# A change to a kernel

A Trainium2 kernel in Tile for eight cores. Each change is traced through the code before it is run; then its result is given, and at the end why.

## The inputs

From the reference program:

~~~python
kernel_name = 'mk_seq_preln_d1_jaxref_r4_1f2186'
~~~

The reference program's inputs, by name, type and shape, before any split over the cores:

~~~text
L0_attn_x: bfloat16 [1, 4096, 512]
L0_attn_A_log: bfloat16 [512, 16]
L0_attn_D: bfloat16 [512]
L0_attn_x_proj_w: bfloat16 [160, 512]
L0_attn_dt_proj_w: bfloat16 [512, 128]
L0_attn_dt_proj_b: bfloat16 [512]
L0_ffn_router_logits: bfloat16 [512, 8]
L0_ffn_gating_einsum: bfloat16 [8, 2, 512, 512]
L0_ffn_linear: bfloat16 [8, 512, 512]
L0_ffn_per_expert_scale: bfloat16 [8]
L0_ffn_router_scale: bfloat16 [512]
~~~

## The kernel

This version passes the check below.

~~~python
import concourse.tile as tile
import concourse.bass as bass
from concourse import mybir
F32 = mybir.dt.float32
BF = mybir.dt.bfloat16
OP = mybir.AluOpType
AF = mybir.ActivationFunctionType
AX = mybir.AxisListType
ET = mybir.EngineType
G = [list(range(8))]
MESH = ("core_a", "core_b", "hbm")
CH = [128, 128, 128, 128]
NC = len(CH)
BASE = [8 * sum(CH[:c]) for c in range(NC)]
def input_shard_spec():
    return {
        "L0_attn_A_log": (MESH, None),
        "L0_ffn_gating_einsum": (MESH, None, None, None),
    }
def kernel(tc, ins, outs):
    nc = tc.nc
    x = ins["L0_attn_x"]
    out = outs[0]
    pid = nc.sync.partition_id()
    dld = [nc.dram_tensor(f"dld{c}", [64, 8, n], F32) for c, n in enumerate(CH)]
    bcd = [nc.dram_tensor(f"bcd{c}", [32, 8, n], F32) for c, n in enumerate(CH)]
    rud = [nc.dram_tensor(f"rud{c}", [128, 8, n], BF) for c, n in enumerate(CH)]
    yrd = [nc.dram_tensor(f"yrd{c}", [n, 8, 64], F32) for c, n in enumerate(CH[:-1])]
    ogd = [nc.dram_tensor(f"ogd{c}", [n, 8, 512], BF) for c, n in enumerate(CH)]
    with tc.sbuf_pool(name="w", bufs=1) as W, tc.sbuf_pool(name="sc", bufs=2) as A:
        early_cm = tc.sbuf_pool(name="early", bufs=1)
        E = early_cm.__enter__()
        xb = W.tile([128, NC, 512], BF, name="xb")
        wx = E.tile([128, 512], BF, name="wx")
        wbc = E.tile([32, 512], BF, name="wbc")
        wdt = E.tile([128, 4, 128], BF, name="wdt")
        brow = W.tile([1, 8, 2, 64], BF, name="brow")
        gl = E.tile([128, 8, 512], BF, name="gl")
        dbc = W.tile([128, 512], BF, name="dbc")
        alog = E.tile([8, 128], BF, name="alog")
        rw = E.tile([128, 4, 8], BF, name="rw")
        rs = E.tile([4, 128], BF, name="rs")
        pes = W.tile([128, 8], BF, name="pes")
        def ldx(c):
            n = CH[c]
            nc.sync.dma_start(out=xb[0:n, c, :], in_=x[0, bass.ds(pid * n + BASE[c], n), :])
        nc.scalar.dma_start(out=wx[:], in_=ins["L0_attn_x_proj_w"][0:128, :])
        nc.scalar.dma_start(out=wdt[:], in_=ins["L0_attn_dt_proj_w"].rearrange("(a p) r -> p a r", p=128))
        ldx(0)
        nc.sync.dma_start(out=wbc[:], in_=ins["L0_attn_x_proj_w"][128:160, :])
        for k in range(2):
            nc.sync.dma_start(out=brow[:, :, k, :], in_=ins["L0_attn_dt_proj_b"].rearrange("(o s d) -> o s d", o=1, s=8))
        nc.sync.dma_start(out=gl[:], in_=ins["L0_ffn_gating_einsum"][0].rearrange("g (a p) f -> p (g a) f", p=128))
        nc.sync.dma_start(out=alog[:], in_=ins["L0_attn_A_log"].rearrange("(j d) n -> j (d n)", j=8))
        nc.sync.dma_start(out=dbc[:], in_=ins["L0_attn_D"][:].partition_broadcast(128))
        for c in range(1, NC):
            ldx(c)
        nc.sync.dma_start(out=rw[:], in_=ins["L0_ffn_router_logits"].rearrange("(a p) e -> p a e", p=128))
        nc.sync.dma_start(out=rs[:], in_=ins["L0_ffn_router_scale"].rearrange("(a p) -> a p", p=128))
        nc.sync.dma_start(out=pes[:], in_=ins["L0_ffn_per_expert_scale"][:].partition_broadcast(128))
        nhalf = W.tile([128, 1], F32, name="nhalf")
        idb = W.tile([128, 128], BF, name="idb")
        idf = W.tile([128, 128], F32, name="idf")
        seld = W.tile([128, 8, 128], BF, name="seld")
        idd = W.tile([128, 2, 128], BF, name="idd")
        sel32 = W.tile([128, 4, 32], F32, name="sel32")
        ones = W.tile([1, 128], BF, name="ones")
        nc.vector.memset(nhalf[:], -0.5)
        nc.vector.memset(ones[:], 1.0)
        kw = dict(allow_small_or_imprecise_dtypes=True)
        it = E.tile([128, 128], F32, name="it")
        nc.gpsimd.iota(it[:], pattern=[[-1, 128]], base=0, channel_multiplier=1, **kw)
        nc.vector.tensor_scalar(idf[:], it[:], 0.0, None, OP.is_equal)
        nc.vector.tensor_copy(idb[:], idf[:])
        it2 = E.tile([128, 2, 2, 64], F32, name="it2")
        nc.gpsimd.iota(it2[:], pattern=[[-64, 2], [0, 2], [-1, 64]], base=0, channel_multiplier=1, **kw)
        nc.vector.tensor_scalar(idd[:], it2[:].rearrange("p a b c -> p a (b c)"), 0.0, None, OP.is_equal)
        def consts():
            t1 = E.tile([128, 1024], BF, name="t1")
            it3 = E.tile([128, 8, 8, 16], BF, name="it3")
            nc.gpsimd.iota(it3[:], pattern=[[-8, 8], [-1, 8], [0, 16]], base=0, channel_multiplier=1, **kw)
            i3 = it3[:].rearrange("p a b c -> p (a b c)")
            nc.vector.tensor_scalar(t1[:], i3, 0.0, None, OP.is_equal)
            nc.vector.scalar_tensor_tensor(seld[:].rearrange("p a b -> p (a b)"), i3, 64.0, t1[:], OP.is_equal, OP.add)
            it5 = E.tile([128, 4, 32], F32, name="it5")
            t2 = E.tile([128, 128], F32, name="t2")
            nc.gpsimd.iota(it5[:], pattern=[[128, 4], [-16, 32]], base=0, channel_multiplier=1, **kw)
            i5 = it5[:].rearrange("p a b -> p (a b)")
            nc.vector.tensor_scalar(t2[:], i5, 0.0, None, OP.is_ge)
            nc.vector.scalar_tensor_tensor(sel32[:].rearrange("p a b -> p (a b)"), i5, 15.0, t2[:], OP.is_le, OP.mult)
        wxT = W.tile([128, 4, 128], BF, name="wxT")
        wbcT = W.tile([128, 4, 32], BF, name="wbcT")
        wdtT = W.tile([128, 8, 2, 64], BF, name="wdtT")
        asc = W.tile([128, 8], F32, name="asc")
        rwf = W.tile([128, 4, 8], F32, name="rwf")
        wg = W.tile([128, 8, 4, 1024], BF, name="wg")
        hlast = W.tile([128, 8], F32, name="hlast")
        yrl = W.tile([128, 8, 64], F32, name="yrl")
        shared = [d[:] for d in dld + bcd + rud + yrd + ogd] + [wg[:].rearrange("p r a h -> p (r a h)"), yrl[:].rearrange("p a b -> p (a b)")]
        cc_cm = tc.collective(replica_groups=G, shared_outs=shared, sems=5 * NC + 4)
        cc = cc_cm.__enter__()
        sems = list(cc.sems)
        def exchange(dst, src, **kw):
            sem = sems.pop()
            inc = cc.remote_dma_broadcast_einops(dst, src, remote_sem=sem, **kw)
            cc.wait_inc(sem, inc, acquire=[dst])
        A2A = dict(rearrange="R P S F -> S P R F")
        AG = dict(repeat="R p f -> S p R f")
        with tc.psum_pool(name="qps", bufs=1) as Q:
            def bank(tag, shape, dt=F32):
                return Q.tile(shape, dt, name=tag, bufs=2)
            xds, recus, BCs = {}, {}, {}
            def prologue(c):
                n = CH[c]
                st = A.tile([128, 6], F32, name="st")
                mv = A.tile([128, 2], F32, name="mv")
                rstd = A.tile([128, 1], F32, name="rstd")
                xc = xb[0:n, c, :]
                nc.vector.bn_stats(st[0:n], xc)
                nc.vector.bn_aggr(mv[0:n], st[0:n])
                nc.vector.tensor_scalar(rstd[0:n], mv[0:n, 1:2], 1e-5, None, OP.add)
                nc.gpsimd.tensor_tensor(rstd[0:n], rstd[0:n], nhalf[0:n], OP.pow)
                yield
                u = A.tile([128, 512], F32, name="u", bufs=1)
                uh = A.tile([128, 512], BF, name="uh", bufs=1)
                ul = A.tile([128, 512], BF, name="ul", bufs=1)
                nc.vector.tensor_scalar(u[0:n], xc, mv[0:n, 0:1], rstd[0:n], OP.subtract, OP.mult)
                nc.scalar.copy(uh[0:n], u[0:n])
                nc.vector.tensor_sub(ul[0:n], u[0:n], uh[0:n])
                xd = A.tile([128, 512], F32, name="xd")
                nc.gpsimd.tensor_mul(xd[0:n], u[0:n], dbc[0:n])
                nc.gpsimd.tensor_add(xd[0:n], xd[0:n], xc)
                xds[c] = xd
                yield
                uT = A.tile([128, 4, 2, n], BF, name="uT", bufs=1)
                for k, src in enumerate((uh, ul)):
                    tp = bank("gp", [128, 4, n], BF)
                    for a in range(4):
                        nc.tensor.transpose(tp[:, a, :], src[0:n, a * 128:(a + 1) * 128], idb[0:n, 0:n])
                    if k:
                        nc.vector.tensor_copy(uT[:, :, k, :], tp[:])
                    else:
                        nc.scalar.copy(uT[:, :, k, :], tp[:])
                yield
                ps_r = bank("up", [128, n])
                ps_b = bank("up", [32, n])
                for dst, w in ((ps_r, wxT), (ps_b, wbcT)):
                    for k in range(2):
                        for a in range(4):
                            nc.tensor.matmul(dst[:], w[:, a, :], uT[:, a, k, :], start=(a + k == 0), stop=(a + k == 4))
                drh = A.tile([128, n], BF, name="drh", bufs=1)
                drl = A.tile([128, n], BF, name="drl", bufs=1)
                nc.scalar.copy(drh[:], ps_r[:])
                nc.vector.tensor_sub(drl[:], ps_r[:], drh[:])
                paybc = A.tile([32, n], F32, name="paybc", bufs=1)
                nc.scalar.copy(paybc[:], ps_b[:])
                yield
                sp = A.tile([128, 8, n], F32, name="sp", bufs=1)
                payu = A.tile([128, 8, n], BF, name="payu", bufs=1)
                for hf in range(2):
                    ps = bank("gp", [128, 4, n])
                    for i in range(4):
                        s = 4 * hf + i
                        nc.tensor.matmul(ps[:, i, :], brow[:, s].rearrange("p a b -> p (a b)"), ones[:, 0:n], start=True, stop=False)
                        lw = wdtT[:, s].rearrange("p a b -> p (a b)")
                        nc.tensor.matmul(ps[:, i, :], lw, drh[:], start=False, stop=False)
                        nc.tensor.matmul(ps[:, i, :], lw, drl[:], start=False, stop=True)
                    nc.scalar.activation(sp[:, 4 * hf:4 * hf + 4, :], ps[:], AF.Softplus)
                for hf in range(2):
                    pu = bank("up", [128, 4, n])
                    for i in range(4):
                        s = 4 * hf + i
                        for k in range(2):
                            nc.tensor.matmul(pu[:, i, :], idd[:, s % 2, :], uT[:, s // 2, k, :], start=(k == 0), stop=(k == 1))
                    sl = slice(4 * hf, 4 * hf + 4)
                    nc.vector.tensor_mul(payu[0:64, sl, :], sp[0:64, sl, :], pu[0:64])
                    nc.vector.tensor_mul(sp[64:128, sl, :], sp[64:128, sl, :], pu[64:128])
                exchange(dld[c][:], sp[0:64], **A2A)
                yield
                nc.scalar.copy(payu[64:128], sp[64:128])
                nc.vector.tensor_sub(payu[64:128], sp[64:128], payu[64:128])
                exchange(bcd[c][:], paybc[:], **AG)
                exchange(rud[c][:], payu[:], **A2A)
                yield
            def ldbc(c):
                T = 8 * CH[c]
                r = []
                recus[c] = A.tile([128, 8, CH[c]], BF, name="recu")
                nc.sync.dma_start(out=recus[c][:], in_=rud[c][:])
                for k in range(2):
                    t = A.tile([128, T], F32, name="Bq" if k == 0 else "Cq")
                    nc.sync.dma_start(out=t[:], in_=bcd[c][16 * k:16 * k + 16].rearrange("p r t -> p (r t)").unsqueeze(0).broadcast_to([8, 16, T]))
                    r.append(t)
                BCs[c] = r
            def wprep():
                tp = bank("gp", [128, 4, 128], BF)
                for a in range(4):
                    nc.tensor.transpose(tp[:, a, :], wx[:, a * 128:(a + 1) * 128], idb[:])
                nc.scalar.copy(wxT[:], tp[:])
                tp = bank("gp", [128, 4, 128], BF)
                for a in range(4):
                    nc.tensor.transpose(tp[:, a, :], wdt[:, a, :], idb[:])
                for k in range(2):
                    nc.vector.tensor_copy(wdtT[:, :, k, :], tp[:].rearrange("p a (s d) -> p (a s) d", s=2))
                tp = bank("up", [128, 4, 32], BF)
                for a in range(4):
                    nc.tensor.transpose(tp[:, a, :], wbc[:, a * 128:(a + 1) * 128], idb[0:32, 0:32])
                nc.scalar.copy(wbcT[:], tp[:])
            def wprep2():
                sm = bank("up", [128, 64], BF)
                nc.tensor.transpose(sm[:, 0:8], alog[:], idb[0:8, 0:8])
                nc.tensor.transpose(sm[:, 32:36], rs[:], idb[0:4, 0:4])
                nc.scalar.activation(asc[:], sm[:, 0:8], AF.Exp)
                nc.vector.tensor_scalar(asc[:], asc[:], -1.0, None, OP.mult)
                rsT = E.tile([128, 4], F32, name="rsT")
                nc.vector.tensor_scalar(rsT[:], sm[:, 32:36], float(512.0 ** -0.5), None, OP.mult)
                for a in range(4):
                    nc.vector.tensor_scalar(rwf[:, a, :], rw[:, a, :], rsT[:, a:a + 1], None, OP.mult)
            wgT = E.tile([128, 4, 1024], BF, name="wgT")
            def wgate(a):
                tpu = Q.tile([128, 2, 512], BF, name="du")
                for m in range(8):
                    nc.tensor.transpose(tpu[:, m // 4, (m % 4) * 128:(m % 4 + 1) * 128], gl[:, m, a * 128:(a + 1) * 128], idb[:])
                nc.vector.tensor_copy(wgT[:, a, :], tpu[:].rearrange("p a b -> p (a b)"))
            def wsend(a):
                exchange(wg[:, :, a, :], wgT[:, a, :], **AG)
            steps = [(c, j) for c in range(NC) for j in range(8)]
            X, Y, DU, yps, yrs = {}, {}, {}, {}, {}
            def ld(s):
                if s >= len(steps):
                    return
                c, j = steps[s]
                T = 8 * CH[c]
                if j == 0:
                    ldbc(c)
                X[s] = A.tile([128, T], F32, name="X", bufs=5)
                nc.sync.dma_start(out=X[s][:], in_=dld[c][8 * j:8 * j + 8].rearrange("p r t -> p (r t)").unsqueeze(1).broadcast_to([8, 16, T]))
            def duB(s):
                if s >= len(steps):
                    return
                c, j = steps[s]
                n = CH[c]
                DU[s] = Q.tile([128, 8 * n], F32, name="du")
                for g in range(2):
                    nc.tensor.matmul(DU[s][:, g * 4 * n:(g + 1) * 4 * n], seld[:, j, :], recus[c][:, 4 * g:4 * g + 4, :], start=True, stop=True)
            def ex(s):
                if s >= len(steps):
                    return
                c, j = steps[s]
                nc.scalar.activation(X[s][:], X[s][:], AF.Exp, scale=asc[:, j:j + 1])
            def db(s):
                if s >= len(steps):
                    return
                c, j = steps[s]
                Y[s] = A.tile([128, 8 * CH[c]], F32, name="Y", bufs=3)
                nc.vector.tensor_mul(Y[s][:], DU[s][:], BCs[c][0][:])
            def sc(s):
                c, j = steps[s]
                T = 8 * CH[c]
                nc.vector.tensor_tensor_scan(Y[s][:], X[s][:], Y[s][:], 0.0 if c == 0 else hlast[:, j:j + 1], OP.mult, OP.add)
                if c < NC - 1:
                    nc.scalar.copy(hlast[:, j:j + 1], Y[s][:, T - 1:T])
            def pm(s):
                c, j = steps[s]
                nc.gpsimd.tensor_mul(X[s][:], Y[s][:], BCs[c][1][:])
            def ns(s):
                if s < 0:
                    return
                c, j = steps[s]
                n = CH[c]
                if j == 0:
                    yps[c] = Q.tile([128, 2, 2 * n], F32, name="y")
                for g in range(4):
                    nc.tensor.matmul(yps[c][32 * g:32 * g + 32, j // 4, :], sel32[:, j % 4, :], X[s][:, g * 2 * n:(g + 1) * 2 * n],
                                     start=(j % 4 == 0), stop=(j % 4 == 3), tile_position=(0, 32 * g), skip_group_check=True)
            M = {}
            def post(c):
                n = CH[c]
                ysb = A.tile([128, 2, 2 * n], F32, name="u2T", bufs=1)
                nc.scalar.copy(ysb[:], yps[c][:])
                yT = bank("gp", [128, 2, 2, 128])
                for jh in range(2):
                    for tb in range(2):
                        nc.tensor.transpose(yT[0:n, jh, tb, :], ysb[:, jh, tb * n:(tb + 1) * n], idf[:])
                yt = A.tile([128, 8, 64], F32, name="yt", bufs=1)
                for jh in range(2):
                    nc.scalar.copy(yt[0:n, :, jh * 32:(jh + 1) * 32].rearrange("p (g t) c -> p t g c", t=2),
                                   yT[0:n, jh].rearrange("p t (g c) -> p t g c", g=4))
                if c < NC - 1:
                    yr = A.tile([128, 8, 64], F32, name="yr", bufs=1)
                    exchange(yrd[c][:], yt[0:n], **A2A)
                    nc.sync.dma_start(out=yr[0:n], in_=yrd[c][:])
                else:
                    yr = yrl
                    exchange(yr[0:n], yt[0:n], **A2A)
                yield
                yield
                x1 = A.tile([128, 512], F32, name="x1")
                st = A.tile([128, 6], F32, name="st")
                mv = A.tile([128, 2], F32, name="mv")
                rstd = A.tile([128, 1], F32, name="rstd")
                r2 = A.tile([128, 1], F32, name="r2")
                nc.vector.tensor_add(x1[0:n], yr[0:n].rearrange("p a b -> p (a b)"), xds[c][0:n])
                nc.vector.bn_stats(st[0:n], x1[0:n])
                nc.vector.bn_aggr(mv[0:n], st[0:n])
                nc.vector.tensor_scalar(rstd[0:n], mv[0:n, 1:2], 1e-5, None, OP.add)
                nc.gpsimd.tensor_tensor(rstd[0:n], rstd[0:n], nhalf[0:n], OP.pow)
                yield
                u2 = A.tile([128, 512], F32, name="u", bufs=1)
                nc.vector.tensor_scalar(u2[0:n], x1[0:n], mv[0:n, 0:1], rstd[0:n], OP.subtract, OP.mult)
                nc.vector.tensor_mul(r2[0:n], mv[0:n, 1:2], rstd[0:n])
                nc.vector.tensor_mul(r2[0:n], r2[0:n], rstd[0:n])
                nc.vector.tensor_scalar(r2[0:n], r2[0:n], 1e-6, None, OP.add)
                nc.gpsimd.tensor_tensor(r2[0:n], r2[0:n], nhalf[0:n], OP.pow)
                tps = bank("gp", [128, 4, n])
                for a in range(4):
                    nc.tensor.transpose(tps[:, a, :], u2[0:n, a * 128:(a + 1) * 128], idf[0:n, 0:n])
                u2T = A.tile([128, 4, n], F32, name="u2T", bufs=1)
                u2b = A.tile([128, 4, n], BF, name="u2b")
                nc.scalar.copy(u2T[:], tps[:])
                nc.scalar.copy(u2b[:], tps[:])
                yield
                lps = bank("up", [128, 8])
                for a in range(4):
                    nc.tensor.matmul(lps[0:n], u2T[:, a, :], rwf[:, a, :], start=(a == 0), stop=(a == 3))
                lg = A.tile([128, 16], F32, name="lg")
                mx = A.tile([128, 8], F32, name="mx")
                nm = A.tile([128, 1], F32, name="nm")
                rep = A.tile([128, 16], F32, name="rep")
                exx = A.tile([128, 8], F32, name="exx")
                wt = A.tile([128, 8], F32, name="wt")
                sm = A.tile([128, 1], F32, name="sm")
                nc.vector.memset(lg[0:n, 8:16], -3e38)
                nc.vector.tensor_scalar(lg[0:n, 0:8], lps[0:n], r2[0:n], None, OP.mult)
                nc.vector.max(mx[0:n], lg[0:n, 0:8])
                nc.vector.tensor_scalar(nm[0:n], mx[0:n, 0:1], -1.0, None, OP.mult)
                nc.vector.memset(mx[0:n, 2:8], -3e38)
                nc.vector.match_replace(rep[0:n], mx[0:n], lg[0:n], 3e38)
                nc.scalar.activation(exx[0:n], lg[0:n, 0:8], AF.Exp, bias=nm[0:n])
                nc.vector.tensor_tensor(wt[0:n], rep[0:n, 0:8], lg[0:n, 0:8], OP.not_equal)
                nc.vector.tensor_mul(wt[0:n], wt[0:n], exx[0:n])
                nc.vector.reduce_sum(sm[0:n], wt[0:n], axis=AX.X)
                nc.vector.reciprocal(sm[0:n], sm[0:n])
                nc.vector.scalar_tensor_tensor(wt[0:n], wt[0:n], sm[0:n], pes[0:n], OP.mult, OP.mult)
                wtp = bank("up", [8, n])
                nc.tensor.transpose(wtp[:], wt[0:n], idf[0:n, 0:n])
                wT = A.tile([8, n], BF, name="wT", bufs=1)
                nc.vector.tensor_copy(wT[:], wtp[:])
                wb = A.tile([128, 8, n], BF, name="wb", bufs=1)
                for hf in range(2):
                    wbp = bank("up", [128, 4, n])
                    for i in range(4):
                        e = 4 * hf + i
                        nc.tensor.matmul(wbp[:, i, :], idb[0:8, e:e + 1].broadcast_to([8, 128]), wT[:], start=True, stop=True)
                    nc.scalar.copy(wb[:, 4 * hf:4 * hf + 4, :], wbp[:])
                M[c] = dict(x1=x1, u2b=u2b, wb=wb)
                experts.extend((c, e) for e in range(8))
                yield
            experts, GU, ACT_ = [], {}, {}
            def uw(k):
                c, e = k
                m = M[c]
                n = CH[c]
                t = A.tile([128, 4, n], BF, name="u2w", bufs=3)
                nc.gpsimd.tensor_mul(t[:], m["u2b"][:], m["wb"][:, e:e + 1, :].broadcast_to([128, 4, n]))
                m[e] = t
            def gu(k):
                c, e = k
                m = M[c]
                n = CH[c]
                gp = bank("gp", [128, 4, n])
                up = bank("up", [128, 4, n])
                for kk, (dst, src) in enumerate(((gp, m["u2b"]), (up, m[e]))):
                    for h in range(4):
                        for a in range(4):
                            o = kk * 512 + h * 128
                            nc.tensor.matmul(dst[:, h, :], wg[:, e, a, o:o + 128], src[:, a, :], start=(a == 0), stop=(a == 3))
                GU[k] = (gp, up)
            def act(k):
                c, e = k
                n = CH[c]
                gp, up = GU.pop(k)
                ge = A.tile([128, 4, n], BF, name="ge")
                ub = A.tile([128, 4, n], BF, name="ub")
                nc.scalar.activation(ge[:], gp[:], AF.Gelu_apprx_tanh)
                nc.scalar.copy(ub[:], up[:])
                ACT_[k] = (ge, ub)
            def mul(k):
                c, e = k
                n = CH[c]
                ge, ub = ACT_.pop(k)
                ac = A.tile([128, 4, n], BF, name="ac")
                nc.vector.tensor_mul(ac[:], ub[:], ge[:])
                ACT_[k] = ac
            def dn(k):
                c, e = k
                n = CH[c]
                ac = ACT_.pop(k)
                if e == 0:
                    M[c]["acc"] = Q.tile([128, 512], F32, name="acc")
                acc = M[c]["acc"]
                for h in range(4):
                    nc.tensor.matmul(acc[0:n], ac[:, h, :], lin[:, e, h, :], start=(e == 0 and h == 0), stop=(e == 7 and h == 3), skip_group_check=True)
                if e == 7:
                    ob = A.tile([128, 512], BF, name="ob", bufs=1)
                    nc.vector.tensor_add(ob[0:n], acc[0:n], M[c]["x1"][0:n])
                    exchange(ogd[c][:], ob[0:n], **AG)
                    nc.sync.dma_start(out=out[0, BASE[c]:BASE[c] + 8 * n, :].rearrange("(r p) f -> p r f", p=n), in_=ogd[c][:])
            p0 = prologue(0)
            next(p0)
            next(p0)
            wprep()
            for _ in p0:
                pass
            consts()
            wprep2()
            for a in range(4):
                wgate(a)
            for a in range(4):
                wsend(a)
            early_cm.__exit__(None, None, None)
            lin_cm = tc.sbuf_pool(name="lin", bufs=1, reuse_waits="tile")
            L = lin_cm.__enter__()
            lin = L.tile([128, 8, 4, 512], BF, name="lin")
            for s in range(3):
                ld(s)
            for e in range(8):
                nc.scalar.dma_start(out=lin[:, e], in_=ins["L0_ffn_linear"][e].rearrange("(a p) f -> p a f", p=128))
            man = tc.manual_schedule(engines={ET.PE, ET.Activation, ET.DVE, ET.Pool, ET.SP})
            man.__enter__()
            tasks = []
            def run_tasks():
                for t in list(tasks):
                    if next(t, "end") == "end":
                        tasks.remove(t)
            ex(0)
            duB(0)
            db(0)
            NS = len(steps)
            pend, cur, s = [], [], 0
            while True:
                scanning = s < NS
                if not scanning and not (tasks or experts or cur or pend):
                    break
                even = s % 2 == 0
                if even:
                    pend, cur = cur, experts[:2]
                    del experts[:2]
                    if scanning:
                        ex(s + 1)
                        ex(s + 2)
                    for k in pend:
                        mul(k)
                    if pend:
                        dn(pend[0])
                    for k in cur:
                        uw(k)
                if not even and len(cur) > 1:
                    gu(cur[1])
                if not even and len(pend) > 1:
                    dn(pend[1])
                if scanning:
                    duB(s + 1)
                    ns(s - 1)
                    sc(s)
                    pm(s)
                    db(s + 1)
                elif s == NS:
                    ns(s - 1)
                if even and cur:
                    gu(cur[0])
                if not even:
                    for k in cur:
                        act(k)
                if s % 8 == 0 and 8 <= s <= NS:
                    tasks.append(post(s // 8 - 1))
                if s % 8 == 0 and s // 8 + 1 < NC and scanning:
                    tasks.append(prologue(s // 8 + 1))
                run_tasks()
                ld(s + 3)
                s += 1
            man.__exit__(None, None, None)
            cc_cm.__exit__(None, None, None)
            lin_cm.__exit__(None, None, None)
~~~

## The check

Each version is built for the chip and then run in the instruction-level simulator with its race detector on. The run must end, and the outputs must be finite and agree with the reference within bounds. A version can fail by a data race, a semaphore race, a deadlock, NaN or inf, wrong values, a read of memory that it has not written, or a refusal by the build. The simulator fills memory that was never written with NaN and refuses most reads of bytes that still belong to an earlier tile. Tile gives a tile its slot at its first write; tiles of one tag take their slots in the order in which the code first writes them, while other ready work may be reordered; a deadlock over slots is found when the kernel is built.

## Change 1, to the kernel above

~~~diff
--- before.py
+++ after.py
@@ -34,7 +34,7 @@
         wx = E.tile([128, 512], BF, name="wx")
         wbc = E.tile([32, 512], BF, name="wbc")
         wdt = E.tile([128, 4, 128], BF, name="wdt")
-        brow = W.tile([1, 8, 2, 64], BF, name="brow")
+        bt = W.tile([8, 2, 64], BF, name="bt")
         gl = E.tile([128, 8, 512], BF, name="gl")
         dbc = W.tile([128, 512], BF, name="dbc")
         alog = E.tile([8, 128], BF, name="alog")
@@ -49,7 +49,7 @@
         ldx(0)
         nc.sync.dma_start(out=wbc[:], in_=ins["L0_attn_x_proj_w"][128:160, :])
         for k in range(2):
-            nc.sync.dma_start(out=brow[:, :, k, :], in_=ins["L0_attn_dt_proj_b"].rearrange("(o s d) -> o s d", o=1, s=8))
+            nc.sync.dma_start(out=bt[:, k, :], in_=ins["L0_attn_dt_proj_b"].rearrange("(s d) -> s d", s=8))
         nc.sync.dma_start(out=gl[:], in_=ins["L0_ffn_gating_einsum"][0].rearrange("g (a p) f -> p (g a) f", p=128))
         nc.sync.dma_start(out=alog[:], in_=ins["L0_attn_A_log"].rearrange("(j d) n -> j (d n)", j=8))
         nc.sync.dma_start(out=dbc[:], in_=ins["L0_attn_D"][:].partition_broadcast(128))
@@ -64,9 +64,7 @@
         seld = W.tile([128, 8, 128], BF, name="seld")
         idd = W.tile([128, 2, 128], BF, name="idd")
         sel32 = W.tile([128, 4, 32], F32, name="sel32")
-        ones = W.tile([1, 128], BF, name="ones")
         nc.vector.memset(nhalf[:], -0.5)
-        nc.vector.memset(ones[:], 1.0)
         kw = dict(allow_small_or_imprecise_dtypes=True)
         it = E.tile([128, 128], F32, name="it")
         nc.gpsimd.iota(it[:], pattern=[[-1, 128]], base=0, channel_multiplier=1, **kw)
@@ -95,8 +93,9 @@
         rwf = W.tile([128, 4, 8], F32, name="rwf")
         wg = W.tile([128, 8, 4, 1024], BF, name="wg")
         hlast = W.tile([128, 8], F32, name="hlast")
+        recu0 = W.tile([128, 8, CH[0]], BF, name="recu0")
         yrl = W.tile([128, 8, 64], F32, name="yrl")
-        shared = [d[:] for d in dld + bcd + rud + yrd + ogd] + [wg[:].rearrange("p r a h -> p (r a h)"), yrl[:].rearrange("p a b -> p (a b)")]
+        shared = [d[:] for d in dld + bcd + rud + yrd + ogd] + [wg[:].rearrange("p r a h -> p (r a h)"), recu0[:].rearrange("p a b -> p (a b)"), yrl[:].rearrange("p a b -> p (a b)")]
         cc_cm = tc.collective(replica_groups=G, shared_outs=shared, sems=5 * NC + 4)
         cc = cc_cm.__enter__()
         sems = list(cc.sems)
@@ -120,28 +119,27 @@
                 nc.vector.bn_aggr(mv[0:n], st[0:n])
                 nc.vector.tensor_scalar(rstd[0:n], mv[0:n, 1:2], 1e-5, None, OP.add)
                 nc.gpsimd.tensor_tensor(rstd[0:n], rstd[0:n], nhalf[0:n], OP.pow)
-                yield
+                yield 1
                 u = A.tile([128, 512], F32, name="u", bufs=1)
                 uh = A.tile([128, 512], BF, name="uh", bufs=1)
                 ul = A.tile([128, 512], BF, name="ul", bufs=1)
                 nc.vector.tensor_scalar(u[0:n], xc, mv[0:n, 0:1], rstd[0:n], OP.subtract, OP.mult)
                 nc.scalar.copy(uh[0:n], u[0:n])
+                yield 1
                 nc.vector.tensor_sub(ul[0:n], u[0:n], uh[0:n])
-                xd = A.tile([128, 512], F32, name="xd")
-                nc.gpsimd.tensor_mul(xd[0:n], u[0:n], dbc[0:n])
-                nc.gpsimd.tensor_add(xd[0:n], xd[0:n], xc)
-                xds[c] = xd
-                yield
                 uT = A.tile([128, 4, 2, n], BF, name="uT", bufs=1)
                 for k, src in enumerate((uh, ul)):
                     tp = bank("gp", [128, 4, n], BF)
                     for a in range(4):
                         nc.tensor.transpose(tp[:, a, :], src[0:n, a * 128:(a + 1) * 128], idb[0:n, 0:n])
-                    if k:
-                        nc.vector.tensor_copy(uT[:, :, k, :], tp[:])
-                    else:
-                        nc.scalar.copy(uT[:, :, k, :], tp[:])
-                yield
+                    nc.scalar.copy(uT[:, :, k, :], tp[:])
+                    if k == 0:
+                        yield 1
+                xd = A.tile([128, 512], F32, name="xd")
+                nc.gpsimd.tensor_mul(xd[0:n], u[0:n], dbc[0:n])
+                nc.gpsimd.tensor_add(xd[0:n], xd[0:n], xc)
+                xds[c] = xd
+                yield 1
                 ps_r = bank("up", [128, n])
                 ps_b = bank("up", [32, n])
                 for dst, w in ((ps_r, wxT), (ps_b, wbcT)):
@@ -154,18 +152,20 @@
                 nc.vector.tensor_sub(drl[:], ps_r[:], drh[:])
                 paybc = A.tile([32, n], F32, name="paybc", bufs=1)
                 nc.scalar.copy(paybc[:], ps_b[:])
-                yield
+                exchange(bcd[c][:], paybc[:], **AG)
+                yield "exp"
                 sp = A.tile([128, 8, n], F32, name="sp", bufs=1)
                 payu = A.tile([128, 8, n], BF, name="payu", bufs=1)
                 for hf in range(2):
                     ps = bank("gp", [128, 4, n])
                     for i in range(4):
                         s = 4 * hf + i
-                        nc.tensor.matmul(ps[:, i, :], brow[:, s].rearrange("p a b -> p (a b)"), ones[:, 0:n], start=True, stop=False)
+                        nc.tensor.matmul(ps[:, i, :], bt[:].rearrange("p a b -> p (a b)"), idb[0:8, s:s + 1].broadcast_to([8, n]), start=True, stop=False)
                         lw = wdtT[:, s].rearrange("p a b -> p (a b)")
                         nc.tensor.matmul(ps[:, i, :], lw, drh[:], start=False, stop=False)
                         nc.tensor.matmul(ps[:, i, :], lw, drl[:], start=False, stop=True)
                     nc.scalar.activation(sp[:, 4 * hf:4 * hf + 4, :], ps[:], AF.Softplus)
+                yield 1
                 for hf in range(2):
                     pu = bank("up", [128, 4, n])
                     for i in range(4):
@@ -175,18 +175,27 @@
                     sl = slice(4 * hf, 4 * hf + 4)
                     nc.vector.tensor_mul(payu[0:64, sl, :], sp[0:64, sl, :], pu[0:64])
                     nc.vector.tensor_mul(sp[64:128, sl, :], sp[64:128, sl, :], pu[64:128])
-                exchange(dld[c][:], sp[0:64], **A2A)
-                yield
-                nc.scalar.copy(payu[64:128], sp[64:128])
-                nc.vector.tensor_sub(payu[64:128], sp[64:128], payu[64:128])
-                exchange(bcd[c][:], paybc[:], **AG)
-                exchange(rud[c][:], payu[:], **A2A)
-                yield
+                    nc.scalar.copy(payu[64:128, sl, :], sp[64:128, sl, :])
+                    if hf == 0:
+                        exchange(dld[c][:], sp[0:64], **A2A)
+                yield 1
+                for hf in range(2):
+                    sl = slice(4 * hf, 4 * hf + 4)
+                    nc.vector.tensor_sub(payu[64:128, sl, :], sp[64:128, sl, :], payu[64:128, sl, :])
+                if c == 0:
+                    exchange(recu0[:], payu[:], **A2A)
+                else:
+                    exchange(rud[c][:], payu[:], **A2A)
+                yield 4
+                ldbc(c)
             def ldbc(c):
                 T = 8 * CH[c]
                 r = []
-                recus[c] = A.tile([128, 8, CH[c]], BF, name="recu")
-                nc.sync.dma_start(out=recus[c][:], in_=rud[c][:])
+                if c == 0:
+                    recus[c] = recu0
+                else:
+                    recus[c] = A.tile([128, 8, CH[c]], BF, name="recu")
+                    nc.sync.dma_start(out=recus[c][:], in_=rud[c][:])
                 for k in range(2):
                     t = A.tile([128, T], F32, name="Bq" if k == 0 else "Cq")
                     nc.sync.dma_start(out=t[:], in_=bcd[c][16 * k:16 * k + 16].rearrange("p r t -> p (r t)").unsqueeze(0).broadcast_to([8, 16, T]))
@@ -231,8 +240,6 @@
                     return
                 c, j = steps[s]
                 T = 8 * CH[c]
-                if j == 0:
-                    ldbc(c)
                 X[s] = A.tile([128, T], F32, name="X", bufs=5)
                 nc.sync.dma_start(out=X[s][:], in_=dld[c][8 * j:8 * j + 8].rearrange("p r t -> p (r t)").unsqueeze(1).broadcast_to([8, 16, T]))
             def duB(s):
@@ -258,6 +265,11 @@
                 c, j = steps[s]
                 T = 8 * CH[c]
                 nc.vector.tensor_tensor_scan(Y[s][:], X[s][:], Y[s][:], 0.0 if c == 0 else hlast[:, j:j + 1], OP.mult, OP.add)
+            def hl(s):
+                if s < 0:
+                    return
+                c, j = steps[s]
+                T = 8 * CH[c]
                 if c < NC - 1:
                     nc.scalar.copy(hlast[:, j:j + 1], Y[s][:, T - 1:T])
             def pm(s):
@@ -278,6 +290,7 @@
                 n = CH[c]
                 ysb = A.tile([128, 2, 2 * n], F32, name="u2T", bufs=1)
                 nc.scalar.copy(ysb[:], yps[c][:])
+                yield 1
                 yT = bank("gp", [128, 2, 2, 128])
                 for jh in range(2):
                     for tb in range(2):
@@ -289,12 +302,12 @@
                 if c < NC - 1:
                     yr = A.tile([128, 8, 64], F32, name="yr", bufs=1)
                     exchange(yrd[c][:], yt[0:n], **A2A)
+                    yield 3
                     nc.sync.dma_start(out=yr[0:n], in_=yrd[c][:])
                 else:
                     yr = yrl
                     exchange(yr[0:n], yt[0:n], **A2A)
-                yield
-                yield
+                yield 2
                 x1 = A.tile([128, 512], F32, name="x1")
                 st = A.tile([128, 6], F32, name="st")
                 mv = A.tile([128, 2], F32, name="mv")
@@ -305,8 +318,8 @@
                 nc.vector.bn_aggr(mv[0:n], st[0:n])
                 nc.vector.tensor_scalar(rstd[0:n], mv[0:n, 1:2], 1e-5, None, OP.add)
                 nc.gpsimd.tensor_tensor(rstd[0:n], rstd[0:n], nhalf[0:n], OP.pow)
-                yield
-                u2 = A.tile([128, 512], F32, name="u", bufs=1)
+                yield 1
+                u2 = A.tile([128, 512], F32, name="u2", bufs=1)
                 nc.vector.tensor_scalar(u2[0:n], x1[0:n], mv[0:n, 0:1], rstd[0:n], OP.subtract, OP.mult)
                 nc.vector.tensor_mul(r2[0:n], mv[0:n, 1:2], rstd[0:n])
                 nc.vector.tensor_mul(r2[0:n], r2[0:n], rstd[0:n])
@@ -319,7 +332,7 @@
                 u2b = A.tile([128, 4, n], BF, name="u2b")
                 nc.scalar.copy(u2T[:], tps[:])
                 nc.scalar.copy(u2b[:], tps[:])
-                yield
+                yield "exp"
                 lps = bank("up", [128, 8])
                 for a in range(4):
                     nc.tensor.matmul(lps[0:n], u2T[:, a, :], rwf[:, a, :], start=(a == 0), stop=(a == 3))
@@ -337,6 +350,7 @@
                 nc.vector.memset(mx[0:n, 2:8], -3e38)
                 nc.vector.match_replace(rep[0:n], mx[0:n], lg[0:n], 3e38)
                 nc.scalar.activation(exx[0:n], lg[0:n, 0:8], AF.Exp, bias=nm[0:n])
+                yield 1
                 nc.vector.tensor_tensor(wt[0:n], rep[0:n, 0:8], lg[0:n, 0:8], OP.not_equal)
                 nc.vector.tensor_mul(wt[0:n], wt[0:n], exx[0:n])
                 nc.vector.reduce_sum(sm[0:n], wt[0:n], axis=AX.X)
@@ -346,6 +360,7 @@
                 nc.tensor.transpose(wtp[:], wt[0:n], idf[0:n, 0:n])
                 wT = A.tile([8, n], BF, name="wT", bufs=1)
                 nc.vector.tensor_copy(wT[:], wtp[:])
+                yield 1
                 wb = A.tile([128, 8, n], BF, name="wb", bufs=1)
                 for hf in range(2):
                     wbp = bank("up", [128, 4, n])
@@ -355,13 +370,12 @@
                     nc.scalar.copy(wb[:, 4 * hf:4 * hf + 4, :], wbp[:])
                 M[c] = dict(x1=x1, u2b=u2b, wb=wb)
                 experts.extend((c, e) for e in range(8))
-                yield
             experts, GU, ACT_ = [], {}, {}
             def uw(k):
                 c, e = k
                 m = M[c]
                 n = CH[c]
-                t = A.tile([128, 4, n], BF, name="u2w", bufs=3)
+                t = A.tile([128, 4, n], BF, name="u2w", bufs=2)
                 nc.gpsimd.tensor_mul(t[:], m["u2b"][:], m["wb"][:, e:e + 1, :].broadcast_to([128, 4, n]))
                 m[e] = t
             def gu(k):
@@ -402,9 +416,14 @@
                 for h in range(4):
                     nc.tensor.matmul(acc[0:n], ac[:, h, :], lin[:, e, h, :], start=(e == 0 and h == 0), stop=(e == 7 and h == 3), skip_group_check=True)
                 if e == 7:
+                    tasks.append(fin(c))
+            def fin(c):
+                    n = CH[c]
+                    acc = M[c]["acc"]
                     ob = A.tile([128, 512], BF, name="ob", bufs=1)
                     nc.vector.tensor_add(ob[0:n], acc[0:n], M[c]["x1"][0:n])
                     exchange(ogd[c][:], ob[0:n], **AG)
+                    yield 4
                     nc.sync.dma_start(out=out[0, BASE[c]:BASE[c] + 8 * n, :].rearrange("(r p) f -> p r f", p=n), in_=ogd[c][:])
             p0 = prologue(0)
             next(p0)
@@ -416,69 +435,107 @@
             wprep2()
             for a in range(4):
                 wgate(a)
-            for a in range(4):
-                wsend(a)
-            early_cm.__exit__(None, None, None)
-            lin_cm = tc.sbuf_pool(name="lin", bufs=1, reuse_waits="tile")
-            L = lin_cm.__enter__()
-            lin = L.tile([128, 8, 4, 512], BF, name="lin")
             for s in range(3):
                 ld(s)
-            for e in range(8):
-                nc.scalar.dma_start(out=lin[:, e], in_=ins["L0_ffn_linear"][e].rearrange("(a p) f -> p a f", p=128))
             man = tc.manual_schedule(engines={ET.PE, ET.Activation, ET.DVE, ET.Pool, ET.SP})
             man.__enter__()
-            tasks = []
-            def run_tasks():
+            tasks, idle = [], {}
+            def point(exp=False):
                 for t in list(tasks):
-                    if next(t, "end") == "end":
+                    w = idle.get(id(t), 0)
+                    if w == "exp":
+                        if not exp:
+                            continue
+                    elif w > 1:
+                        idle[id(t)] = w - 1
+                        continue
+                    w = next(t, "end")
+                    if w == "end":
                         tasks.remove(t)
+                    else:
+                        idle[id(t)] = w
             ex(0)
             duB(0)
             db(0)
             NS = len(steps)
-            pend, cur, s = [], [], 0
-            while True:
-                scanning = s < NS
-                if not scanning and not (tasks or experts or cur or pend):
-                    break
+            pend, cur = [], []
+            for s in range(NS):
                 even = s % 2 == 0
+                if s % 8 == 0 and s >= 8:
+                    tasks.append(post(s // 8 - 1))
+                if s % 8 == (1 if s >= 8 else 0) and s // 8 + 1 < NC:
+                    tasks.append(prologue(s // 8 + 1))
                 if even:
                     pend, cur = cur, experts[:2]
                     del experts[:2]
-                    if scanning:
-                        ex(s + 1)
-                        ex(s + 2)
-                    for k in pend:
-                        mul(k)
+                    for k in cur:
+                        if k[1] not in M[k[0]]:
+                            uw(k)
+                    ex(s + 1)
                     if pend:
                         dn(pend[0])
-                    for k in cur:
+                elif len(cur) > 1:
+                    gu(cur[1])
+                point()
+                if not even and cur:
+                    act(cur[0])
+                duB(s + 1)
+                ns(s - 1)
+                sc(s)
+                if even and len(pend) > 1:
+                    mul(pend[1])
+                hl(s - 1)
+                pm(s)
+                if even:
+                    ex(s + 2)
+                point(even)
+                db(s + 1)
+                if even:
+                    if cur:
+                        gu(cur[0])
+                else:
+                    if len(pend) > 1:
+                        dn(pend[1])
+                    if len(cur) > 1:
+                        act(cur[1])
+                    if cur:
+                        mul(cur[0])
+                point()
+                if 1 <= s <= 4:
+                    wsend(s - 1)
+                if s == 5:
+                    early_cm.__exit__(None, None, None)
+                    lin_cm = tc.sbuf_pool(name="lin", bufs=1, reuse_waits="tile")
+                    L = lin_cm.__enter__()
+                    lin = L.tile([128, 8, 4, 512], BF, name="lin")
+                if 5 <= s <= 12:
+                    e = s - 5
+                    nc.sync.dma_start(out=lin[:, e], in_=ins["L0_ffn_linear"][e].rearrange("(a p) f -> p a f", p=128))
+                ld(s + 3)
+            hl(NS - 1)
+            ns(NS - 1)
+            tasks.append(post(NC - 1))
+            if len(pend) > 1 and NS % 2:
+                dn(pend[1])
+            if len(cur) > 1:
+                mul(cur[1])
+            prev = cur
+            while experts or prev or tasks:
+                if experts:
+                    k = experts.pop(0)
+                    if k[1] not in M[k[0]]:
                         uw(k)
-                if not even and len(cur) > 1:
-                    gu(cur[1])
-                if not even and len(pend) > 1:
-                    dn(pend[1])
-                if scanning:
-                    duB(s + 1)
-                    ns(s - 1)
-                    sc(s)
-                    pm(s)
-                    db(s + 1)
-                elif s == NS:
-                    ns(s - 1)
-                if even and cur:
-                    gu(cur[0])
-                if not even:
-                    for k in cur:
-                        act(k)
-                if s % 8 == 0 and 8 <= s <= NS:
-                    tasks.append(post(s // 8 - 1))
-                if s % 8 == 0 and s // 8 + 1 < NC and scanning:
-                    tasks.append(prologue(s // 8 + 1))
-                run_tasks()
-                ld(s + 3)
-                s += 1
+                    gu(k)
+                    if experts:
+                        uw(experts[0])
+                    act(k)
+                    mul(k)
+                    prev.append(k)
+                    if len(prev) > 1:
+                        dn(prev.pop(0))
+                elif prev:
+                    dn(prev.pop(0))
+                point(True)
             man.__exit__(None, None, None)
             cc_cm.__exit__(None, None, None)
             lin_cm.__exit__(None, None, None)
~~~

### Trace

1. Hunks in order.
- `brow`/`ones` give way to `bt` [8,2,64], with two DMAs into it.
- `recu0` [128,8,128] BF is added to W and to `shared`.
- `prologue` gains counted yields. The `uT` copies go to ScalarE, `xd` moves, `bcd` is sent earlier, the bias matmul changes, `payu` is split by half, chunk 0 is sent to `recu0`, and `ldbc` is called at the end.
- `ld` loses `ldbc`. `hl` is split out of `sc`.
- `post` gains yields, and tag `u2` replaces the shared `u`. `u2w` goes from 3 to 2 buffers.
- `fin` becomes a task.
- The main loop gets `point`, three times a step. `wsend`, the exit of E and the `lin` loads move into the loop. The tail is a loop of its own.

2. Bias. `bt[:].rearrange(...)` is [8,128] and the moving operand is `idb[0:8, s:s+1].broadcast_to([8, n])`. The product is the sum over p of bt[p,m]·I[p,s], which is row s of the bias on every column. Both operands start at partition 0 in SBUF, and both DMAs fill all 8 rows for k=0 and k=1. The new form is legal and equal to the old one.

3. Semaphores. Each chunk uses bcd, dld, rud or recu0, yrd or yrl, and ogd: 5·4 = 20, plus 4 `wsend`, which is 24 = `5 * NC + 4`. `sems.pop()` never repeats one. `recu0` is acquired by its `wait_inc`, and `recus[0] = recu0` is set in `ldbc(0)` before `duB(0)`.

4. Space in bytes per partition.
- W: xb 4096, dbc 1024, pes and nhalf 64, idb 256, idf 512, seld 2048, idd 512, sel32 512, wxT 1024, wbcT 256, wdtT 2048, asc 32, rwf 128, wg 65536, hlast 32, recu0 2048, yrl 2048, bt 256. Sum 82432.
- A: four stat tags 256, u 2048, uh and ul 2048, xd 4096, uT 2048, drh and drl 512, paybc 512, sp 4096, payu 2048, recu 4096, Bq and Cq 16384, X 20480, Y 12288, u2T, yt and yr 6144, x1 4096, u2 2048, u2b 2048, router smalls 576, wT 256, wb 2048, u2w 2048, ge, ub and ac 6144, ob 1024. Sum 97344.
- lin: 32768, larger than E.
- Total 212544, against about 208 KiB, of which about 212,800 can be used. It fits by about 300; the Trainium skill on SBUF gives about 208 KiB usable.

5. Does a scan operand come too late? `ex(s+1)` runs at even s and `ex(s+2)` later in the same step, so X[s] is ready before `sc(s)`. `hl(s-1)` follows `sc(s)`; `hlast` column 0 is written at s=1 and read at s=8. Y has 3 slots: `db(s+1)` needs Y[s-2], last read by `hl(s-2)` at step s-1. X has 5: `ld(s+3)` needs X[s-2], last read by `ns(s-2)` at s-1. DU has 1: `duB(s+1)` follows `db(s)` of the previous step. All these close.

6. Does `prologue` deliver in time? For c=1, appended at s=0, `dld` goes out at the third point of s=2 and `ldbc(1)` at the second point of s=4; `ld(8)` is at s=5 and `duB(8)` at s=7. For c=2, appended at s=9, `dld` goes out at s=12, before `ld(16)` at s=13; `ldbc(2)` runs at s=14, before `duB(16)` at s=15. A leftover `idle` entry at generator end is 1, so a reused id does not delay a task.

7. `post` against `ns`. At s=8 `tasks.append(post(0))` comes first, and the first `point()` runs `nc.scalar.copy(ysb[:], yps[c][:])`. `ns(s - 1)`, here `ns(7)`, stands after that point. Is j=7 in the copied sum? No: in code order the copy precedes the matmul of j=7, whose 8 channels are still the zeros that j=4 to 6 gave those rows. Tile orders the later matmul after the read, so there is no race, but 8 of each core's 64 channels lose y in chunks 0 to 2. That would give finite wrong values, if the run gets that far.

8. PSUM slots, tags `gp` and `up`, 2 each. With `manual_schedule` over PE and Activation, the printed order is taken as the order of each engine. `gu(cur[0])` at even s takes one slot of each tag; `gu(cur[1])` at the next odd s takes the second. Then comes `point()`, and only then `act(cur[0])`, which frees the first. Can a task want a slot at that odd first point?

9. Chunk 0's `post`: s=8 p1 copy, p2 yT (yield 3), s=9 p2 the `yr` DMA (yield 2), s=10 p1 x1, p2 tps ("exp"), s=12 p2 lps, p3 wtp, s=13 p1 `wb`, then `experts.extend`. At s=13 `cur` is empty, so this passes. Expert pairs follow: s=14 (0,1), s=16 (2,3), s=18 (4,5), s=20 (6,7).

10. Chunk 1's `post`, appended at s=16: p1 copy, p2 yT, s=17 p2 DMA, s=18 p1 x1, p2 tps, "exp" passed at s=20 p2 (lps), p3 `wtp`, s=21 p1 the `wb` part. At s=20 `gu` of expert 6 holds one `up` slot from before p3. At s=21 `gu(cur[1])` of expert 7 writes its `up` tile into the other.

11. Then at s=21 p1 `wbp = bank("up", [128, 4, n])` is first written by PE. Both `up` slots are held, by experts 6 and 7. The release needs `act(cur[0])`, whose `nc.scalar.copy(ub[:], up[:])` stands after this `point()`. Before it on ScalarE stands `nc.scalar.copy(wb[:, 4 * hf:4 * hf + 4, :], wbp[:])`, which waits for the very matmul that waits for the slot. `manual_schedule` keeps ScalarE's printed order, so `act(6)` cannot overtake. The cycle is PE `wbp` → release by `act(6)` → ScalarE copy of `wb` → PE `wbp`. Emptying order among free slots does not matter, because none is free.

12. Other places, briefly. `early_cm.__exit__` at s=5 follows all four `wsend`; with `reuse_waits="tile"` the `lin` loads still wait for the users of the bytes they take. `lin` is first read by `dn` at s=16, after the last load at s=12. `u2w` with 2 buffers: `uw` at even s reuses slots read by the previous pair's `gu`, which closes. In the tail `gu(k)` and `act(k)` sit in one trip before `point(True)`.

13. Two faults stand: the early read of `yps` (step 7) and the slot cycle at s=21 (step 11). The cycle follows from fixed engine order and is met while the kernel is built, before any value exists. The forecast is a deadlock over the `up` slots, ahead of the wrong values.

Verdict before the run: it deadlocks (chance of passing: 3 in 100).

### Result

The version deadlocked.

~~~text
concourse.bass_interp.DeadlockException: Deadlock detected!
Tile up_1555 (needed by I-1556, InstMatmult from kernel.py::369) is waiting for a slot of tag 'up' (without tag= or offset=, a tile's tag is its name) of pool 'qps' (bufs=2); all of that tag's slots are held by up_1450, up_1521.
Tile X_1663 (needed by I-1664, InstDMACopy from kernel.py::244) is waiting for a slot of tag 'X' (without tag= or offset=, a tile's tag is its name) of pool 'sc' (bufs=5); all of that tag's slots are held by X_1192, X_1312, X_1374, X_1518, X_1597.
If the tiles on a line above must be live at the same time, raise bufs= for their tag or give some of them another tag.
Core 0, ins I-1557, InstMatmult from kernel.py::369 deadlocked waiting for instruction I-1556, InstMatmult from kernel.py::369 to start in instruction I-1557
Core 0, ins I-1558, InstMatmult from kernel.py::369 deadlocked waiting for instruction I-1556, InstMatmult from kernel.py::369 to start in instruction I-1558
Core 0, ins I-1560, InstTensorCopy from kernel.py::370 deadlocked waiting for instruction I-1557, InstMatmult from kernel.py::369 to complete in instruction I-1560
Core 0, ins I-1560, InstTensorCopy from kernel.py::370 deadlocked waiting for instruction I-1559, InstMatmult from kernel.py::369 to complete in instruction I-1560
Core 0, ins I-1560, InstTensorCopy from kernel.py::370 deadlocked waiting for instruction I-1558, InstMatmult 
~~~

## Trying a fix

Step 11 found it: up_1555 is `wbp` at s=21, needed by I-1556, while up_1450 and up_1521 belong to experts 6 and 7. The wait of X_1663 follows, since `ns(20)` stands behind it on PE. Step 7's early read of `yps` is mended too.

~~~diff
--- before.py
+++ after.py
@@ -477,9 +477,9 @@
                 elif len(cur) > 1:
                     gu(cur[1])
-                point()
                 if not even and cur:
                     act(cur[0])
+                ns(s - 1)
+                point()
                 duB(s + 1)
-                ns(s - 1)
                 sc(s)
                 if even and len(pend) > 1:
~~~

`act(cur[0])` now precedes the tasks at odd steps, so one `gp` and one `up` slot come free without them. `ns(7)` precedes the copy of `yps[0]`, so j=7 is in the sum. Task points, `xd` reuse and space stay as they were; `ns(s - 1)` needs `pm(s - 1)`, which stands in the step before. In the tail `ac` waits for a later `dn`, without a cycle. The risk left is an unseen race. Chance of passing: 82 in 100.

The patched version passed the check.

The run confirms that the build now orders all instructions and the outputs agree with the reference; the patched version was not run on a chip. Moving `act(cur[0])` cures the slot cycle. At odd steps it gives up starting the tasks' ScalarE work ahead of that `act`, and at all steps their PE work ahead of `ns(s - 1)`. No run tested moving `act(cur[0])` alone, so step 7's wrong values rest on the code.

## Why change 1 failed

The rule is the code's own: `up` has two slots, and between the second `gu` and the first `act` both are held. A task there must not put ScalarE work that waits for such a slot ahead of that `act`, because each engine keeps its printed order. In the passing kernel `run_tasks()` stood at the end of a step, after `act` for both experts at odd s, so at most one slot was held there. It also stood after `ns(s - 1)`, which kept the sum in `yps` whole.

On a chip. The build stops while the instructions are being ordered, so no program exists and nothing reaches a chip.

The trace in hindsight. The forecast was right. Step 11 decided it, on the counts of steps 9 and 10. Steps 8 and 11 rest on the printed order being each engine's order, which the failing result bears out. Step 7's second fault, `ysb` copied before `ns(7)`, never showed in a run, because the build stopped first. The patched version does not have it: `ns(s - 1)` now stands before the first `point()`, so all eight j are in the sum when a task copies it.

To carry over. When side tasks are moved to new points inside a manually ordered loop, list for each point which PSUM slots of a shared tag are held there, and, where all are held, check that the instruction freeing one does not stand, on its engine, behind an instruction of the task that waits for that slot. Check too that each sum a task reads is complete at its new point.
